# A change to a kernel

A Trainium2 kernel in raw Bass. Each change is traced through the code before it is run; then its result is given, and at the end why.

## The inputs

From the reference program:

~~~python
kernel_name = 'mk_sandwich_d1_jaxref_r4_37f604'
~~~

The reference program's inputs, by name, type and shape:

~~~text
L0_attn_x: float32 [4, 2048, 256]
L0_ffn_wqkv: float32 [2, 256, 1536]
L0_ffn_q_scale: float32 [2, 64]
L0_ffn_k_scale: float32 [2, 64]
L0_ffn_wo: float32 [2, 512, 256]
L0_ffn_ln_g: float32 [2, 256]
L0_ffn_ln_b: float32 [2, 256]
L0_ffn_w1: float32 [2, 256, 1364]
L0_ffn_b1: float32 [2, 1364]
L0_ffn_w2: float32 [2, 682, 256]
L0_ffn_b2: float32 [2, 256]
~~~

## The kernel

This version passes the check below. Parts that the changes do not touch are left out, as marked.

~~~python
from contextlib import ExitStack
import numpy as np
import concourse.bass as bass
import concourse.mybir as mybir
F32, F32R = mybir.dt.float32, mybir.dt.float32r
F16, BF16, I32 = mybir.dt.float16, mybir.dt.bfloat16, mybir.dt.int32
ALU = mybir.AluOpType
ACT = mybir.ActivationFunctionType
AX = mybir.AxisListType
RED_MAX = bass.bass_isa.ReduceOp.max
ds = bass.ds
P = 128
B, S, D = 4, 2048, 256
KD = D // P
WPB = S // P
NW = B * WPB
LAYERS, HEADS, DH = 2, 8, 64
INNER = HEADS * DH
HP = HEADS // 2
HID = int(D * 4 * 2 / 3)
HC = -(-HID // P)
HPAD = HC * P
EPS = 1e-5
QK_SCALE = 8.0
MASKED, ABOVE_ALL = 1e30, 3e38
EVEN_MASK, ODD_MASK = 3, 4
XS_SCALE = 2.0 ** 9
W1_TOP = 2.0 ** 13
NT = LAYERS * NW
BLOCKS_PER_BATCH = WPB + 1
STREAM_BLOCKS = NT + NT // WPB
SLOTS = 4
LAST_SLOT = NT + 5
FILL_GROUPS = 2
PARTS = ((0, 0), (0, 1), (1, 0))
HALVINGS = DH.bit_length() - 1
W1_BANKS = (0, 1, 6, 3, 4, 5)
def wait(eng, sem, count):
    if not (isinstance(count, int) and count <= 0):
        eng.wait_ge(sem, count)
def wait_apart(eng, sem, count, passed):
    if not (isinstance(count, int) and count <= 0):
        eng.wait_ge(sem, count)
        eng.sem_inc(passed, 1)
def stream_block(t):
    return t + t // WPB + 1
def phase_a(nc, x_in, ident_in, x2_dram, xs_dram, xp_dram):
# ... lines 48 to 58 left out
    with ExitStack() as ctx:
        def sb(name, shape, dt=F32):
            return ctx.enter_context(nc.sbuf_tensor("a_" + name, shape, dt))
        def sem(name):
            return ctx.enter_context(nc.semaphore("a_" + name))
# ... lines 64 to 68 left out
        E = sb("E", [P, 2, WPB, S], F16)
# ... lines 70 to 89 left out
        ps = ctx.enter_context(nc.psum_tensor("a_ps", [P, 8, 512], F32))
# ... lines 91 to 158 left out
            def norm(g):
                pool.wait_ge(varn_ready, g + 1)
                nc.gpsimd.tensor_tensor(rstd_n[:], var_n[:], mhalf[:, 0:1], ALU.pow).then_inc(rstdn_ready, 1)
            def low_part(n, u):
                pool.wait_ge(xn_hi, n + 1)
                nc.gpsimd.tensor_tensor(xn_hl[:, u, 1, :], xn[:, ds(n % WPB, 1), :], xn_hl[:, u, 0, :], ALU.subtract).then_inc(xn_lo, 1)
# ... lines 165 to 181 left out
                def norms(i, u, more):
                    g = b * WPB + i
                    pool.wait_ge(varc_ready, g + 1)
                    nc.gpsimd.tensor_tensor(pow_c[:], var_c[:], mhalf[:, 0:1], ALU.pow).then_inc(powc, 1)
                    pool.wait_ge(powc, g + 1)
                    nc.gpsimd.tensor_tensor(rstd_c[:], pow_c[:], unscale[:], ALU.mult).then_inc(rstdc_ready, 1)
                    if more:
                        norm(g + 1)
                    pool.wait_ge(varx_ready, g + 1)
                    nc.gpsimd.tensor_tensor(rstd_x[:], var_x[:], mhalf[:, 0:1], ALU.pow).then_inc(rstdx_ready, 1)
                    if more:
                        low_part(g + 1 + WPB, 1 - u)
# ... lines 194 to 201 left out
        def _(dve):
            dve.wait_ge(consts_in, 16)
            nc.vector.tensor_copy(ident[:], ident_f[:]).then_inc(consts, 1)
            def prep_stats(g):
                tile = xn[:, ds(g % WPB, 1), :]
                nc.vector.bn_stats(st_n[:], tile).then_inc(stn, 1)
                wait_apart(dve, stn, g + 1, passed_dve)
                nc.vector.bn_aggr(mv_n[:], st_n[:]).then_inc(mvn, 1)
                dve.wait_ge(mvn, g + 1)
                nc.vector.tensor_scalar(var_n[:], mv_n[:, 1:2], EPS, None, ALU.add).then_inc(varn_ready, 1)
            def normalise(n, u, mean, rstd):
                tile = xn[:, ds(n % WPB, 1), :]
                nc.vector.tensor_scalar(tile, tile, mean, rstd, ALU.subtract, ALU.mult).then_inc(xn_ready, 1)
                dve.wait_ge(xn_ready, n + 1)
                wait(dve, trans_done, n - 1)
                nc.vector.tensor_scalar(xn_hl[:, u, 0, :], tile, 1.0, None, ALU.mult).then_inc(xn_hi, 1)
# ... lines 218 to 228 left out
            with dve.Fori(0, B) as b:
                def row_max(j):
                    g = b * WPB + j
                    u = j % 2
                    for part in range(2):
                        dve.wait_ge(scores_done, 2 * g + part + 1)
                        banks = ds(chunks * u + part * (chunks - 1), 1 if part else chunks - 1)
                        nc.vector.tensor_reduce(negmax_part[:, ds(u, 1), part], ps[:, banks, :].rearrange("p c n -> p (c n)"),
                                                AX.X, ALU.max, negate=True).then_inc(part_max, 1)
                    dve.wait_ge(part_max, 2 * g + 2)
                    nc.vector.tensor_tensor(negmax[:, ds(u, 1)], negmax_part[:, ds(u, 1), 0], negmax_part[:, ds(u, 1), 1], ALU.min).then_inc(max_ready, 1)
                def low_part(j):
                    g = b * WPB + j
                    u = j % 2
                    dve.wait_ge(e_full, e_full_start + 2 * g + 2)
                    nc.vector.tensor_scalar(colsum_s[:, ds(u, 1)], colsum[:, ds(u, 1), 0], colsum[:, ds(u, 1), 1], 1.0 / XS_SCALE,
                                            ALU.add, ALU.mult).then_inc(sum_scaled, 1)
                    nc.vector.tensor_tensor(E[:, 1, ds(j, 1), :], e32[:], E[:, 0, ds(j, 1), :], ALU.subtract).then_inc(e_lo, 1)
                    dve.wait_ge(sum_scaled, g + 1)
                    dve.wait_ge(xs_full, xs_full_start + g - 1)
                    nc.vector.reciprocal(inv_sum[:, ds(u, 1)], colsum_s[:, ds(u, 1)]).then_inc(inv_ready, 1)
# ... lines 250 to 254 left out
                def next_stats(i):
                    g = b * WPB + i
                    if isinstance(i, int) and i % (WPB // loads) == 0:
                        wait_apart(dve, x_loaded, x_loaded_start + 16 * (b * loads + i // (WPB // loads) + 1), passed_dve)
                    prep_stats(g)
                def next_norm(i, u):
                    g = b * WPB + i
                    dve.wait_ge(rstdn_ready, g + 1)
                    normalise(g + WPB, u, mv_n[:, 0:1], rstd_n[:])
                def finish(i, bank, more):
# ... lines 265 to 290 left out
                    dve.wait_ge(xo_out[u], 16 * (g // 2) + 16)
                    nc.vector.tensor_scalar(xo[:, u, :], x2[:, u, :], mv_x[:, 0:1], rstd_x[:], ALU.subtract, ALU.mult).then_inc(xo_ready, 1)
                next_stats(0)
                next_norm(0, 0)
# ... lines 295 to 302 left out
        def _(act):
            def keep_transposed(n, u):
                act.wait_ge(trans_done, n + 1)
                nc.scalar.copy(xnT[:, :, :, ds((n % WPB) * P, P)], ps_tr[u]).then_inc(xnT_ready, 1)
            with act.Fori(0, WPB // 2) as h:
                for u in range(2):
                    keep_transposed(2 * h + u, u)
            with act.Fori(0, B) as b:
                with act.Fori(0, WPB // 2) as h:
                    for u in range(2):
# ... lines 313 to 315 left out
                        act.wait_ge(max_ready, g + 1)
                        nc.scalar.activation(E[:, 0, ds(j, 1), :], scores, ACT.Exp, bias=negmax[:, u:u + 1]).then_inc(e_hi, 1)
                        act.wait_ge(e_lo, e_lo_start + g)
                        for half in range(2):
# ... lines 320 to 326 left out
        def _(pe):
            def transposes(n, u):
                pe.wait_ge(xn_lo, n + 1)
                wait(pe, xnT_ready, n - 1)
                for part in range(2):
                    for k in range(KD):
                        last = nc.tensor.transpose(ps_tr[u][:, part, k, :], xn_hl[:, u, part, k * P:(k + 1) * P], ident[:])
                last.then_inc(trans_done, 1)
            pe.wait_ge(consts, 1)
            for n in range(2):
# ... lines 337 to 340 left out
            with pe.Fori(0, B) as b:
                with pe.Fori(0, WPB // 2) as h:
                    for u in range(2):
                        g = b * WPB + 2 * h + u
                        rows = ds((2 * h + u) * P, P)
                        for n in range(chunks):
# ... lines 347 to 353 left out
                            if n >= chunks - 2:
                                last.then_inc(scores_done, 1)
                def products(i, bank, j):
                    for a, c in ((0, 0), (0, 1), (1, 0)):
                        last = nc.tensor.matmul(ps[:, bank, 0:D], E[:, a, j, ds(i * P, P)], xs[:, c, j, :],
                                                start=(j == 0 and a == 0 and c == 0), stop=(j == WPB - 1 and a == 1))
                    if j == WPB - 1:
                        last.then_inc(ctx_done, 1)
                def context(i, bank):
                    pe.wait_ge(ctx_free, b * WPB + i + 1)
                    for j in range(WPB):
                        products(i, bank, j)
# ... lines 366 to 385 left out
def in_range(t):
    return not isinstance(t, int) or 0 <= t < NT
def slots(eng, run):
    per_layer = NW // SLOTS
    done = 0
    for l in range(LAYERS):
        first = l * per_layer + FILL_GROUPS
        end = min((l + 1) * per_layer, NT // SLOTS - 1)
        for s in range(done, first * SLOTS):
            run(s, s % SLOTS, s // 2, lambda t: t // NW)
        with eng.Fori(first, end) as i:
            for r in range(SLOTS):
                run(SLOTS * i + r, r, SLOTS // 2 * i + r // 2, lambda t: l)
        done = end * SLOTS
    for s in range(done, LAST_SLOT + 1):
        run(s, s % SLOTS, s // 2, lambda t: t // NW)
def phase_b(nc, w, consts, x2_dram, xs_dram, xp_dram, rot_dram, out):
# ... lines 403 to 409 left out
    HALF = D // 2
    with ExitStack() as keep:
        def sb(name, shape, dt=F32):
            return keep.enter_context(nc.sbuf_tensor("b_" + name, shape, dt))
# ... lines 414 to 424 left out
        ps = keep.enter_context(nc.psum_tensor("b_ps", [P, 8, 512], F32))
        with ExitStack() as ctx:
            def sb(name, shape, dt=F32):
                return ctx.enter_context(nc.sbuf_tensor("p_" + name, shape, dt))
            def sem(name):
                return ctx.enter_context(nc.semaphore("p_" + name))
# ... lines 431 to 449 left out
            def _(sp):
                sp.dma_start(wqkv_f[:].rearrange("p l k n -> p (l k) n"), w["wqkv"].rearrange("l (k p) n -> p (l k) n", p=P)).then_inc(loaded_qkv, 16)
                sp.wait_ge(cleared, 3)
                for l in range(LAYERS):
                    for half in range(2):
                        sp.dma_start(w1_f[:, l, :, half * HPAD:half * HPAD + HID],
                                     w["w1"][l, :, half * HID:(half + 1) * HID].rearrange("(k p) n -> p k n", p=P)).then_inc(loaded_w1, 16)
                        b1_half = w["b1"][l, half * HID:(half + 1) * HID]
                        sp.dma_start(b1_f[:, l, half, 0:full], b1_half[0:full * P].rearrange("(c p) -> p c", p=P), allow_slow_non_contiguous=True).then_inc(loaded_w1, 16)
                        sp.dma_start(b1_f[0:rest, l, half, full:HC], b1_half[full * P:HID].rearrange("(p c) -> p c", c=1), allow_slow_non_contiguous=True).then_inc(loaded_w1, 16)
                    sp.dma_start(w2[:, l, 0:full, :], w["w2"][l, 0:full * P, :].rearrange("(c p) d -> p c d", p=P)).then_inc(loaded_w1, 16)
                sp.dma_start(b2[:], w["b2"].partition_broadcast(P)).then_inc(loaded_wo, 16)
                sp.dma_start(lg[:], w["ln_g"].rearrange("l (k p) -> p l k", p=P), allow_slow_non_contiguous=True).then_inc(loaded, 16)
                sp.dma_start(lb[:], w["ln_b"].rearrange("l (k p) -> p l k", p=P), allow_slow_non_contiguous=True).then_inc(loaded, 16)
                sp.dma_start(w2[0:rest, :, full, :], w["w2"][:, full * P:HID, :].rearrange("l p d -> p l d")).then_inc(loaded, 16)
                sp.dma_start(ident_f[:], consts["ident"]).then_inc(loaded, 16)
# ... lines 466 to 469 left out
                for n, name in enumerate(("q_scale", "k_scale")):
                    half = DH // 2
                    sp.dma_start(head_scale[:, n, 0], w[name].partition_broadcast(P)).then_inc(loaded_rot, 16)
                    sp.dma_start(head_scale[:, n, 1, :, 0:half], w[name][:, half:DH].partition_broadcast(P)).then_inc(loaded_rot, 16)
                    sp.dma_start(head_scale[:, n, 1, :, half:DH], w[name][:, 0:half].partition_broadcast(P)).then_inc(loaded_rot, 16)
                sp.dma_start(wo_f[:].rearrange("p l h d -> p (l h) d"), w["wo"].rearrange("l (h p) d -> p (l h) d", p=P)).then_inc(loaded_wo, 16)
                sp.wait_ge(loaded_wo, 32)
# ... lines 477 to 481 left out
            def _(pool):
                nc.gpsimd.memset(w1_f[:, :, :, HID:HPAD], 0.0).then_inc(cleared, 1)
                nc.gpsimd.memset(w1_f[:, :, :, HPAD + HID:2 * HPAD], 0.0)
                nc.gpsimd.memset(b1_f[:, :, :, full:HC], 0.0).then_inc(cleared, 1)
                nc.gpsimd.memset(w2[:, :, full, :], 0.0).then_inc(cleared, 1)
                nc.gpsimd.memset(mhalf[:], -0.5).then_inc(cleared, 1)
                pool.wait_ge(cleared, 4)
                pool.wait_ge(top_ready, LAYERS)
                nc.gpsimd.partition_all_reduce(top_all[:], top[:], P, RED_MAX).then_inc(top_shared, 1)
                pool.wait_ge(top_shared, 1)
            @block.tensor
            def _(pe):
                pe.wait_ge(loaded_w1, 16 * DMAS_W1)
                pe.wait_ge(loaded, 16 * DMAS)
                pe.wait_ge(cleared, 4)
                for l in range(LAYERS):
                    for c in range(2 * HC):
                        for k in range(KD):
                            last = nc.tensor.matmul(ps[:, l, c:c + 1], w1_f[:, l, k, c * P:(c + 1) * P], lb[:, l, k:k + 1], start=(k == 0), stop=(k == KD - 1))
                last.then_inc(bias_done, 1)
            @block.scalar
            def _(act):
                act.wait_ge(loaded_qkv, 16)
                for l in range(LAYERS):
                    nc.scalar.copy(wqkv[:, l, 0], wqkv_f[:, l]).then_inc(qkv_hi, 1)
                act.wait_ge(loaded_wo, 32)
                for l in range(LAYERS):
                    nc.scalar.copy(wo[:, l, 0], wo_f[:, l]).then_inc(wo_hi, 1)
            @block.vector
            def _(dve):
# ... lines 512 to 519 left out
                for l in range(LAYERS):
                    nc.vector.tensor_reduce(top[:, l:l + 1], w1_f[:, l].rearrange("p k n -> p (k n)"), AX.X, ALU.max, apply_absolute_value=True).then_inc(top_ready, 1)
                for l in range(LAYERS):
                    dve.wait_ge(qkv_hi, l + 1)
# ... lines 524 to 527 left out
                for n in range(4):
                    for l in range(LAYERS):
                        windows = rot_all[:, n, l * WPB:(l + 1) * WPB, :]
                        nc.vector.tensor_tensor(windows, windows, head_scale[:, n // 2, n % 2, l:l + 1, :].to_broadcast([P, WPB, DH]), ALU.mult).then_inc(rot_scaled, 1)
                dve.wait_ge(top_shared, 1)
                nc.vector.tensor_scalar(top_min[:], top_all[:], 1e-30, None, ALU.max).then_inc(step, 1)
# ... lines 534 to 547 left out
                    nc.vector.tensor_scalar(w2[:, l], w2[:, l], w1_unit[:, l:l + 1], None, ALU.mult)
                    nc.vector.tensor_tensor(b1g[:, l, :], ps[:, l, HC:2 * HC], b1_f[:, l, 1, :], ALU.add)
                    nc.vector.tensor_tensor(b1_f[:, l, 0, :], ps[:, l, 0:HC], b1_f[:, l, 0, :], ALU.add).then_inc(bias_added, 1)
                    dve.wait_ge(bias_added, l + 1)
                    nc.vector.tensor_scalar(b1a[:, l, :], b1_f[:, l, 0, :], w1_scale[:, l:l + 1], None, ALU.mult)
        with ExitStack() as ctx:
            def sb(name, shape, dt=F32):
                return ctx.enter_context(nc.sbuf_tensor("b_" + name, shape, dt))
            def sem(name):
                return ctx.enter_context(nc.semaphore("b_" + name))
            rot = sb("rot", [P, 2, 4, DH])
            hx = sb("hx", [P, 2, D])
            xr = sb("xr", [P, 2, D])
            hT_hi, hT_lo = sb("hT_hi", [P, KD, P], F32R), sb("hT_lo", [P, KD, P], F32R)
            v = sb("v", [P, 4, INNER])
            kT = sb("kT", [P, 2, HEADS, 2 * P], F32R)
            sq = sb("sq", [P, 2 * HEADS, DH])
            ss_min = sb("ss_min", [P, 2 * HEADS])
            rn = sb("rn", [P, 2, 2 * HEADS])
            t1, t2 = sb("t1", [P, 2, INNER]), sb("t2", [P, 2, INNER])
            qr, kr = sb("qr", [P, INNER]), sb("kr", [P, INNER])
            qT = sb("qT", [P, 2, HP, P], F32R)
            negmax = sb("negmax", [P, HEADS])
            mask_now = sb("mask_now", [P, 2 * P], BF16)
            probs = sb("probs", [P, HEADS, 2 * P])
            rowsum, rinv = sb("rowsum", [P, HEADS]), sb("rinv", [P, HEADS])
            probsT = sb("probsT", [P, HP, 512])
            oT = sb("oT", [P, 2, HP, P], F32R)
            xp = sb("xp", [P, 2, D])
            xb = sb("xb", [P, 4, D])
            h2 = sb("h2", [P, 2, D])
            st2, mv2, var2, rstd2 = sb("st2", [P, 6]), sb("mv2", [P, 2]), sb("var2", [P, 1]), sb("rstd2", [P, 1])
            xh, xh_hl = sb("xh", [P, D]), sb("xh_hl", [P, 2, D], F16)
            h2T = sb("h2T", [P, 2, KD, 2 * P], F16)
            gl = sb("gl", [P, 2, 2 * P])
            hid = sb("hid", [P, HC, 2 * P])
            xpp = sb("xpp", [P, 2, D])
            stf, mvf = sb("stf", [P, 2, 6]), sb("mvf", [P, 2, 2])
            varf, rstdf = sb("varf", [P, 2]), sb("rstdf", [P, 2])
            x2 = sb("x2", [P, 2, D])
            fin = sb("fin", [P, 2, D])
            rot_loaded, passed_dve, passed_sp = sem("rot_loaded"), sem("passed_dve"), sem("passed_sp")
            hx_loaded, xr_loaded, h2_loaded, x2_loaded = (sem(n) for n in ("hx_loaded", "xr_loaded", "h2_loaded", "x2_loaded"))
            xp_stored, xpp_stored, fin_stored = (sem(n) for n in ("xp_stored", "xpp_stored", "fin_stored"))
            hT_done, hT_hi_kept, hT_lo_kept = (sem(n) for n in ("hT_done", "hT_hi_kept", "hT_lo_kept"))
            v_done, q_done, k_done, v_kept = (sem(n) for n in ("v_done", "q_done", "k_done", "v_kept"))
            q_sq, k_sq = sem("q_sq"), sem("k_sq")
            q_terms, k_terms = sem("q_terms"), sem("k_terms")
            ss_halved, ss_ready, rn_ready = sem("ss_halved"), sem("ss_ready"), sem("rn_ready")
            qr_ready, kr_sum, kr_ready = sem("qr_ready"), sem("kr_sum"), sem("kr_ready")
            kT_done, qT_done, kT_hi, kT_lo, qT_hi, qT_lo = (sem(n) for n in (
                "kT_done", "qT_done", "kT_hi", "kT_lo", "qT_hi", "qT_lo"))
            scores_done, mask_ready = sem("scores_done"), sem("mask_ready")
            scores_kept, exp_done = sem("scores_kept"), sem("exp_done")
            rinv_ready, probs_ready = sem("rinv_ready"), sem("probs_ready")
            pT_done, pT_kept = sem("pT_done"), sem("pT_kept")
            pv_done, oT_hi, oT_lo, wo_done, xp_ready, xb_ready = (sem(n) for n in ("pv_done", "oT_hi", "oT_lo", "wo_done", "xp_ready", "xb_ready"))
            st2_ready, mv2_ready, var2_ready, rstd2_ready = (sem(n) for n in ("st2_ready", "mv2_ready", "var2_ready", "rstd2_ready"))
            xh_ready, xh_hi, xh_lo, h2T_done, h2T_kept = (sem(n) for n in ("xh_ready", "xh_hi", "xh_lo", "h2T_done", "h2T_kept"))
            w1_done, gelu_done, hid_ready = sem("w1_done"), sem("gelu_done"), sem("hid_ready")
            w2_done, xpp_ready = sem("w2_done"), sem("xpp_ready")
            stf_ready, mvf_ready, varf_ready = sem("stf_ready"), sem("mvf_ready"), sem("varf_ready")
            rstdf_ready, xf_ready, fin_ready = sem("rstdf_ready"), sem("xf_ready"), sem("fin_ready")
            ps_h2T = ps[:, 7, 0:D].bitcast(F16).rearrange("p (a k n) -> p a k n", a=2, k=KD)
            vk_cleared = sem("vk_cleared")
            block = ctx.enter_context(nc.Block())
            def by_head(ap):
                return ap.rearrange("p (h d) -> p h d", d=DH)
            def by_pair(ap):
                return ap.rearrange("p (h n) -> p h n", h=HP)
            @block.sync
            def _(sp):
                def load_hx(t, parity):
                    n = stream_block(t)
                    sp.dma_start(hx[:, parity, 0:HALF], xs_v[:, ds(n, 1), 0:HALF]).then_inc(hx_loaded, 16)
                    sp.dma_start(hx[:, parity, HALF:D], xs_prev[:, ds(n - 1, 1), HALF:D]).then_inc(hx_loaded, 16)
                def load_rot(t, parity):
                    sp.dma_start(rot[:, parity], rot_v[:, ds((t // NW) * WPB + t % WPB, 1), :]).then_inc(rot_loaded, 16)
                load_hx(0, 0)
                load_rot(0, 0)
                def run(s, r, pairs, layer):
                    j = pairs - 3
                    f = j - NW // 2
                    if r % 2 == 0 and in_range(2 * j) and layer(2 * j) == 0:
# ... lines 632 to 667 left out
            def _(pe):
                def transpose_hx(t, r):
                    pe.wait_ge(hx_loaded, 32 * (t + 1))
                    wait(pe, h2T_kept, t - 3)
                    for k in range(KD):
                        last = nc.tensor.transpose(ps[:, 7, k * P:(k + 1) * P], hx[:, r % 2, k * P:(k + 1) * P], ident_f[:])
                    last.then_inc(hT_done, 1)
                def transpose_h2(t):
                    if in_range(t):
                        pe.wait_ge(xh_hi, t + 1)
                        pe.wait_ge(xh_lo, t + 1)
                        if in_range(t + 1):
                            pe.wait_ge(oT_lo, t + 2)
                        else:
                            pe.wait_ge(h2T_kept, t)
                        for part in range(2):
                            for k in range(KD):
                                last = nc.tensor.transpose(ps_h2T[:, part, k, :], xh_hl[:, part, k * P:(k + 1) * P], ident_h[:])
                        last.then_inc(h2T_done, 1)
                def run(s, r, pairs, layer):
                    t = s - 1
                    if in_range(t):
                        pe.wait_ge(kr_ready, t + 1)
                        wait(pe, scores_kept, HEADS * t)
                        if r % 2 == 1:
                            wait(pe, hid_ready, HC * (pairs - 2) + W1_BANKS.index(6) + 1)
                        for p in range(HP):
                            last = nc.tensor.transpose(ps[:, 6, p * P:(p + 1) * P], kr[:, p * P:(p + 1) * P], ident_f[:])
                        last.then_inc(kT_done, 1)
                        pe.wait_ge(qr_ready, t + 1)
                        pe.wait_ge(v_kept, t + 1)
                        wait(pe, xp_ready, s - 2)
                        for p in range(HP):
                            last = nc.tensor.transpose(ps[:, 2, p * P:(p + 1) * P], qr[:, p * P:(p + 1) * P], ident_f[:])
                        last.then_inc(qT_done, 1)
                    if in_range(s):
                        pe.wait_ge(hT_hi_kept, s + 1)
                        pe.wait_ge(hT_lo_kept, s + 1)
                        for bank, done in ((0, q_done), (1, k_done), (2, v_done)):
                            if bank == 2:
                                wait(pe, qT_lo, s)
                            else:
                                wait(pe, (q_terms, k_terms)[bank], 3 * s)
                                if r % 2 == 1:
                                    wait(pe, hid_ready, HC * (pairs - 2) + bank + 1)
                            for k in range(KD):
                                for a, hT, part in ((0, hT_hi, 0), (1, hT_hi, 1), (2, hT_lo, 0)):
                                    last = nc.tensor.matmul(ps[:, bank, :], hT[:, k, :],
                                                            wqkv[:, ds(layer(s), 1), part, k, bank * INNER:(bank + 1) * INNER],
                                                            start=(k == 0 and a == 0), stop=(k == KD - 1 and a == 2))
                            last.then_inc(done, 1)
                    t = s - 2
                    if in_range(t):
                        if r % 2 == 0:
                            wait(pe, xpp_ready, s - 4)
                        else:
                            wait(pe, hid_ready, HC * (pairs - 1))
                        for p in range(HP):
                            if p == HP - 1 and in_range(s - 1):
                                pe.wait_ge(kT_lo, 2 * s)
                            pe.wait_ge(probs_ready, HEADS * t + 2 * p + 2)
                            for n in range(4):
                                last = nc.tensor.transpose(ps[:, 3 + p, n * P:(n + 1) * P],
                                                           probs[:, 2 * p + n // 2, (n % 2) * P:(n % 2 + 1) * P], ident_f[:])
                            last.then_inc(pT_done, 1)
                        pe.wait_ge(v_kept, t + 1)
                        if not in_range(s):
                            pe.wait_ge(h2T_kept, s - 3)
                        for p in range(HP):
                            pe.wait_ge(pT_kept, HP * t + p + 1)
                            for c in range(2):
                                window = (r - 2 - (r + c) % 2) % 4
                                for h in range(2):
                                    last = nc.tensor.matmul(ps[h * DH:(h + 1) * DH, 7, p * P:(p + 1) * P],
                                                            v[:, window, (2 * p + h) * DH:(2 * p + h + 1) * DH],
                                                            probsT[:, p, (2 * h + c) * P:(2 * h + c + 1) * P],
                                                            start=(c == 0), stop=(c == 1))
                        last.then_inc(pv_done, 1)
                    t = s - 1
                    if in_range(t):
                        pe.wait_ge(kT_lo, 2 * (t + 1))
                        pe.wait_ge(qT_lo, t + 1)
                        for p in range(HP):
                            if p == HP // 2:
                                transpose_h2(s - 3)
                            for h in range(2):
                                for a, (qp, kp) in enumerate(PARTS):
                                    last = nc.tensor.matmul(ps[:, 3 + p, h * 2 * P:(h + 1) * 2 * P], qT[:, qp, p, :], kT[:, kp, 2 * p + h, :],
                                                            start=(a == 0), stop=(a == 2))
                            last.then_inc(scores_done, 1)
                    else:
                        transpose_h2(s - 3)
                    t = s - 2
                    if in_range(t):
                        pe.wait_ge(oT_lo, t + 1)
                        if in_range(s):
                            pe.wait_ge(v_kept, s + 1)
                        else:
                            pe.wait_ge(xp_ready, s - 2)
                        for p in range(HP):
                            for a, (op, wp) in enumerate(PARTS):
                                last = nc.tensor.matmul(ps[:, 2, 0:D], oT[:, op, p, :], wo[:, ds(layer(t), 1), wp, p, :],
                                                        start=(p == 0 and a == 0), stop=(p == HP - 1 and a == 2))
                        last.then_inc(wo_done, 1)
                    if in_range(s + 1):
                        transpose_hx(s + 1, r + 1)
                    j = pairs - 2
                    if r % 2 == 0 and in_range(2 * j):
# ... lines 776 to 778 left out
                        for c, bank in enumerate(W1_BANKS):
                            if bank < 2 and in_range(s):
                                pe.wait_ge((q_terms, k_terms)[bank], 3 * (s + 1))
                            if bank > 2 and in_range(s - 1):
                                pe.wait_ge(scores_kept, HEADS * (s - 1) + 2 * (bank - 3) + 2)
                            for half in range(2):
                                for k in range(KD):
                                    for a, (wp, hp) in enumerate(PARTS):
                                        first = half * HPAD + c * P
                                        last = nc.tensor.matmul(ps[:, bank, half * 2 * P:(half + 1) * 2 * P],
                                                                w1[:, ds(layer(2 * j), 1), wp, k, first:first + P], h2T[:, hp, k, :],
                                                                start=(k == 0 and a == 0), stop=(k == KD - 1 and a == 2))
                            last.then_inc(w1_done, 1)
                    if r % 2 == 1 and in_range(2 * j):
                        pe.wait_ge(hid_ready, HC * (j + 1))
                        if in_range(s - 1):
                            pe.wait_ge(scores_kept, HEADS * (s - 1) + 2)
                        for n in range(2):
                            for c in range(HC):
                                last = nc.tensor.matmul(ps[:, 3, n * D:(n + 1) * D], hid[:, c, n * P:(n + 1) * P], w2[:, ds(layer(2 * j), 1), c, :],
                                                        start=(c == 0), stop=(c == HC - 1))
                        last.then_inc(w2_done, 1)
                transpose_hx(0, 0)
                slots(pe, run)
            @block.scalar
            def _(act):
                def keep_hT(t):
                    act.wait_ge(hT_done, t + 1)
                    wait(act, k_done, t)
                    nc.scalar.copy(hT_hi[:], ps[:, 7, 0:D].rearrange("p (k n) -> p k n", k=KD)).then_inc(hT_hi_kept, 1)
                def keep_h2T(t, r, pairs):
                    if in_range(t):
                        act.wait_ge(h2T_done, t + 1)
                        if r % 2 == 1:
                            wait(act, w1_done, HC * (pairs - 1))
                        n = (r - 3) % 2
                        nc.scalar.copy(h2T[:, :, :, n * P:(n + 1) * P], ps_h2T).then_inc(h2T_kept, 1)
                def run(s, r, pairs, layer):
                    t = s - 1
                    if in_range(t):
                        act.wait_ge(kT_done, t + 1)
                        wait(act, scores_done, HP * t)
                        par = (r - 1) % 2
                        for h in range(2):
                            rows = slice(h * DH, (h + 1) * DH)
                            nc.scalar.copy(kT[rows, 0, h::2, par * P:(par + 1) * P], by_pair(ps[rows, 6, :])).then_inc(kT_hi, 1)
                        act.wait_ge(qT_done, t + 1)
                        nc.scalar.copy(qT[:, 0], by_pair(ps[:, 2, :])).then_inc(qT_hi, 1)
                    if in_range(s):
                        wait(act, ss_ready, s)
                        act.wait_ge(q_done, s + 1)
                        nc.scalar.activation(sq[:, 0:HEADS, :], by_head(ps[:, 0, :]), ACT.Square).then_inc(q_sq, 1)
                        act.wait_ge(k_done, s + 1)
                        nc.scalar.activation(sq[:, HEADS:2 * HEADS, :], by_head(ps[:, 1, :]), ACT.Square).then_inc(k_sq, 1)
                        act.wait_ge(v_done, s + 1)
                        wait(act, pv_done, s - 2)
                        nc.scalar.copy(v[:, r, :], ps[:, 2, :]).then_inc(v_kept, 1)
                    t = s - 2
                    if in_range(t):
                        wait(act, pv_done, t)
                        for p in range(HP):
                            act.wait_ge(pT_done, HP * t + p + 1)
                            nc.scalar.copy(probsT[:, p, :], ps[:, 3 + p, :]).then_inc(pT_kept, 1)
                        act.wait_ge(pv_done, t + 1)
                        wait(act, wo_done, t)
                        nc.scalar.copy(oT[:, 0], by_pair(ps[:, 7, :])).then_inc(oT_hi, 1)
                    t = s - 1
                    if in_range(t):
                        for p in range(HP):
                            if p == HP // 2:
                                keep_h2T(s - 3, r, pairs)
                            for h in range(2 * p, 2 * p + 2):
                                act.wait_ge(scores_kept, HEADS * t + h + 1)
                                nc.scalar.activation(probs[:, h, :], probs[:, h, :], ACT.Exp, bias=negmax[:, h:h + 1], scale=-1.0,
                                                     accum_out=rowsum[:, h:h + 1]).then_inc(exp_done, 1)
                    else:
                        keep_h2T(s - 3, r, pairs)
                    if in_range(s + 1):
                        keep_hT(s + 1)
                    j = pairs - 2
                    if r % 2 == 0 and in_range(2 * j):
                        for c, bank in enumerate(W1_BANKS):
                            wait(act, hid_ready, HC * j + c - 1)
                            act.wait_ge(w1_done, HC * j + c + 1)
                            nc.scalar.activation(gl[:, c % 2, :], ps[:, bank, 2 * P:4 * P], ACT.Gelu,
                                                 bias=b1g[:, ds(layer(2 * j), 1), c], scale=w1_unit[:, ds(layer(2 * j), 1)]).then_inc(gelu_done, 1)
                act.wait_ge(vk_cleared, 2)
                keep_hT(0)
                slots(act, run)
            @block.vector
            def _(dve):
                def keep_hT(t):
                    dve.wait_ge(hT_hi_kept, t + 1)
                    nc.vector.tensor_tensor(hT_lo[:], ps[:, 7, 0:D].rearrange("p (k n) -> p k n", k=KD), hT_hi[:], ALU.subtract).then_inc(hT_lo_kept, 1)
                def rotate(s, r, n, squared, terms, used):
                    if in_range(s):
                        dve.wait_ge(rot_loaded, 16 * (s + 1))
                        dve.wait_ge(squared, s + 1)
                        wait(dve, used, s)
                        x = by_head(ps[:, n, :])
                        half = DH // 2
                        def factor(which, lo, hi):
                            return rot[:, r % 2, which:which + 1, lo:hi].to_broadcast([P, HEADS, hi - lo])
                        t2_h = by_head(t2[:, n, :])
                        nc.vector.tensor_tensor(by_head(t1[:, n, :]), x, factor(2 * n, 0, DH), ALU.mult).then_inc(terms, 1)
                        nc.vector.tensor_tensor(t2_h[:, :, 0:half], x[:, :, half:DH], factor(2 * n + 1, 0, half), ALU.mult).then_inc(terms, 1)
                        nc.vector.tensor_tensor(t2_h[:, :, half:DH], x[:, :, 0:half], factor(2 * n + 1, half, DH), ALU.mult).then_inc(terms, 1)
                def floor_norms(s):
                    if in_range(s):
                        dve.wait_ge(ss_halved, HALVINGS * (s + 1))
                        wait(dve, rn_ready, s)
                        nc.vector.tensor_scalar(ss_min[:], sq[:, :, 0], 1e-24, None, ALU.max).then_inc(ss_ready, 1)
                def layer_output(j, r, layer):
                    if r % 2 == 0 and in_range(2 * j):
                        dve.wait_ge(w2_done, j + 1)
                        if layer(2 * j) == 0:
                            wait(dve, xpp_stored, 16 * j)
                        else:
                            dve.wait_ge(xpp_stored, 16 * (NW // 2))
                        for n in range(2):
                            dve.wait_ge(xb_ready, 2 * j + n + 1)
                            nc.vector.tensor_tensor(xpp[:, n, :], ps[:, 3, n * D:(n + 1) * D], xb[:, (r - 6 + n) % 4, :], ALU.add).then_inc(xpp_ready, 1)
                def output_stats(j, r, layer):
                    f = j - NW // 2
                    if r % 2 == 0 and in_range(2 * j) and layer(2 * j) == 1:
                        for n in range(2):
                            dve.wait_ge(xpp_ready, 2 * j + n + 1)
                            nc.vector.bn_stats(stf[:, n, :], xpp[:, n, :]).then_inc(stf_ready, 1)
                        for n in range(2):
                            wait_apart(dve, stf_ready, 2 * f + n + 1, passed_dve)
                            nc.vector.bn_aggr(mvf[:, n, :], stf[:, n, :]).then_inc(mvf_ready, 1)
                        dve.wait_ge(mvf_ready, 2 * f + 2)
                        nc.vector.tensor_scalar(varf[:], mvf[:, :, 1], EPS, None, ALU.add).then_inc(varf_ready, 1)
                def output_norm(j, r, layer):
                    f = j - NW // 2
                    if r % 2 == 0 and in_range(2 * j) and layer(2 * j) == 1:
                        dve.wait_ge(rstdf_ready, f + 1)
                        wait(dve, fin_stored, 16 * f)
                        for n in range(2):
                            nc.vector.tensor_scalar(fin[:, n, :], xpp[:, n, :], mvf[:, n, 0:1], rstdf[:, n:n + 1],
                                                    ALU.subtract, ALU.mult).then_inc(xf_ready, 1)
                def oT_low(t):
                    if in_range(t):
                        dve.wait_ge(oT_hi, t + 1)
                        nc.vector.tensor_tensor(oT[:, 1], by_pair(ps[:, 7, :]), oT[:, 0], ALU.subtract).then_inc(oT_lo, 1)
                def run(s, r, pairs, layer):
                    t = s - 1
                    if in_range(t):
                        par = (r - 1) % 2
                        for h in range(2):
                            rows = slice(h * DH, (h + 1) * DH)
                            at = (rows, slice(h, HEADS, 2), slice(par * P, (par + 1) * P))
                            dve.wait_ge(kT_hi, 2 * t + h + 1)
                            nc.vector.tensor_tensor(kT[at[0], 1, at[1], at[2]], by_pair(ps[rows, 6, :]), kT[at[0], 0, at[1], at[2]],
                                                    ALU.subtract).then_inc(kT_lo, 1)
                        dve.wait_ge(qT_hi, t + 1)
                        nc.vector.tensor_tensor(qT[:, 1], by_pair(ps[:, 2, :]), qT[:, 0], ALU.subtract).then_inc(qT_lo, 1)
                    layer_output(pairs - 3, r, layer)
                    t = s - 3
                    if in_range(t):
                        dve.wait_ge(h2_loaded, 32 * (t + 1))
                        nc.vector.bn_stats(st2[:], h2[:, (r - 3) % 2, :]).then_inc(st2_ready, 1)
                        wait_apart(dve, st2_ready, t + 1, passed_dve)
                        nc.vector.bn_aggr(mv2[:], st2[:]).then_inc(mv2_ready, 1)
                        dve.wait_ge(mv2_ready, t + 1)
                        nc.vector.tensor_scalar(var2[:], mv2[:, 1:2], EPS, None, ALU.add).then_inc(var2_ready, 1)
                    rotate(s, r, 0, q_sq, q_terms, qr_ready)
                    t = s - 3
                    if in_range(t):
                        dve.wait_ge(rstd2_ready, t + 1)
                        wait(dve, xh_lo, t)
                        nc.vector.tensor_scalar(xh[:], h2[:, (r - 3) % 2, :], mv2[:, 0:1], rstd2[:], ALU.subtract, ALU.mult).then_inc(xh_ready, 1)
                        dve.wait_ge(xh_ready, t + 1)
                        wait(dve, h2T_done, t)
# ... lines 953 to 956 left out
                    if in_range(t):
                        dve.wait_ge(rn_ready, t + 1)
                        which = mask_now[:] if r == 1 else mask[:, EVEN_MASK if r == 3 else ODD_MASK, :]
                        if r == 1:
                            dve.wait_ge(mask_ready, t // SLOTS + 1)
                        wait(dve, pT_done, HP * t)
                        for p in range(HP):
                            if p == HP - 1:
                                floor_norms(s)
                            wait_apart(dve, scores_done, HP * t + p + 1, passed_dve)
                            for h in range(2 * p, 2 * p + 2):
                                nc.vector.tensor_tensor_reduce(probs[:, h, :], ps[:, 3 + p, (h % 2) * 2 * P:(h % 2 + 1) * 2 * P], which,
# ... lines 969 to 972 left out
                    def normalise(p):
                        t = s - 1
                        if in_range(t):
                            dve.wait_ge(exp_done, HEADS * t + 2 * p + 2)
                            nc.vector.reciprocal(rinv[:, 2 * p:2 * p + 2], rowsum[:, 2 * p:2 * p + 2]).then_inc(rinv_ready, 1)
                            dve.wait_ge(rinv_ready, HP * t + p + 1)
                            for h in range(2 * p, 2 * p + 2):
                                nc.vector.tensor_scalar(probs[:, h, :], probs[:, h, :], rinv[:, h:h + 1], None, ALU.mult).then_inc(probs_ready, 1)
# ... lines 981 to 1005 left out
            def _(pool):
                def run(s, r, pairs, layer):
                    if r == 0 and in_range(s):
                        wait(pool, scores_kept, HEADS * (s - 3))
                        nc.gpsimd.tensor_copy(mask_now[:], mask[:, ds((s // SLOTS) % (WPB // SLOTS), 1), :]).then_inc(mask_ready, 1)
                    t = s - 3
                    if in_range(t):
                        pool.wait_ge(var2_ready, t + 1)
                        nc.gpsimd.tensor_tensor(rstd2[:], var2[:], mhalf[:, 0:1], ALU.pow).then_inc(rstd2_ready, 1)
                        pool.wait_ge(xh_hi, t + 1)
                        nc.gpsimd.tensor_tensor(xh_hl[:, 1, :], xh[:], xh_hl[:, 0, :], ALU.subtract).then_inc(xh_lo, 1)
                    if in_range(s):
                        pool.wait_ge(q_terms, 3 * (s + 1))
# ... lines 1019 to 1028 left out
                        pool.wait_ge(ss_ready, s + 1)
                        wait(pool, scores_kept, HEADS * (s - 1))
                        nc.gpsimd.tensor_tensor(rn[:, r % 2, :], ss_min[:], mhalf[:], ALU.pow).then_inc(rn_ready, 1)
                    j = pairs - 3
# ... lines 1033 to 1036 left out
                    if in_range(s):
# ... lines 1038 to 1040 left out
                        nc.gpsimd.tensor_tensor(by_head(kr[:]), by_head(t1[:, 1, :]),
                                                rn[:, r % 2, HEADS:2 * HEADS].unsqueeze(2).to_broadcast([P, HEADS, DH]), ALU.mult).then_inc(kr_ready, 1)
                    t = s - 2
                    if in_range(t):
                        pool.wait_ge(xp_ready, t + 1)
                        wait(pool, xpp_ready, t - 3)
                        nc.gpsimd.tensor_tensor(xb[:, (r - 2) % 4, :], xp[:, r % 2, :], b2[:, ds(layer(t), 1), :], ALU.add).then_inc(xb_ready, 1)
                    j = pairs - 3
                    f = j - NW // 2
                    if r % 2 == 0 and in_range(2 * j) and layer(2 * j) == 1:
                        pool.wait_ge(xf_ready, 2 * f + 2)
                        pool.wait_ge(x2_loaded, 16 * (f + 1))
                        nc.gpsimd.tensor_tensor(fin[:], fin[:], x2[:], ALU.add).then_inc(fin_ready, 1)
                nc.gpsimd.memset(v[:], 0.0).then_inc(vk_cleared, 1)
                nc.gpsimd.memset(kT[:].bitcast(F32), 0.0).then_inc(vk_cleared, 1)
                slots(pool, run)
def build(nc, x, wqkv, q_scale, k_scale, wo, ln_g, ln_b, w1, b1, w2, b2, ident, rot, mask, out):
    x2_dram = nc.dram_tensor("x2_dram", [NW * P, D], F32).ap()
    xs_dram = nc.dram_tensor("xs_dram", [STREAM_BLOCKS * P, D], F32).ap()
    xp_dram = nc.dram_tensor("xp_dram", [STREAM_BLOCKS * P, D], F32).ap()
    rot_dram = nc.dram_tensor("rot_dram", [LAYERS * S, 4, DH], F32).ap()
    phase_a(nc, x, ident, x2_dram, xs_dram, xp_dram)
    weights = dict(wqkv=wqkv, q_scale=q_scale, k_scale=k_scale, wo=wo, ln_g=ln_g, ln_b=ln_b, w1=w1, b1=b1, w2=w2, b2=b2)
    phase_b(nc, weights, dict(ident=ident, rot=rot, mask=mask), x2_dram, xs_dram, xp_dram, rot_dram, out)
def rotary_tables():
    f = np.float32
    half = np.arange(0, DH, 2, dtype=f)
    inv_freq = f(1) / np.power(10000.0, (half / f(DH)).astype(np.float64)).astype(f)
    t = np.arange(S, dtype=f)
    freqs = t[:, None] * inv_freq[None, :]
    base = (half + f(0.4 * DH)) / f(1.4 * DH)
# ... lines 1072 to 1074 left out
    both = lambda lo, hi: np.concatenate([lo, hi], axis=1)
# ... lines 1076 to 1078 left out
def window_masks():
    i, j = np.arange(P)[:, None], np.arange(P)[None, :]
    own, before = np.where(j <= i, 0.0, MASKED), np.where(j >= i, 0.0, MASKED)
    none = np.full((P, P), MASKED)
    kinds = [(own, none)] + (WPB // SLOTS - 1) * [(own, before)] + [(before, own)]
    return np.stack([np.concatenate(kind, axis=1) for kind in kinds]).astype(np.float32)
_INS = ["L0_attn_x", "L0_ffn_wqkv", "L0_ffn_q_scale", "L0_ffn_k_scale", "L0_ffn_wo", "L0_ffn_ln_g", "L0_ffn_ln_b", "L0_ffn_w1", "L0_ffn_b1",
        "L0_ffn_w2", "L0_ffn_b2"]
def kernel(**inputs):
# ... lines 1088 to 1094 left out
    args = [nc.dram_tensor(name, a.shape, mybir.dt.from_np(a.dtype), kind="ExternalInput").ap() for name, a in arrays.items()]
    out = nc.dram_tensor("out_0_dram", (B, S, D), F32, kind="ExternalOutput").ap()
# ... lines 1097 to 1100 left out
~~~

## The check

Each version is built for the chip and then run in the instruction-level simulator with its race detector on. The run must end, and the outputs must be finite and agree with the reference within bounds. A version can fail by a data race, a semaphore race, a deadlock, NaN or inf, wrong values, a read of memory that it has not written, or a refusal by the build. The simulator fills memory that was never written with NaN and refuses most reads of bytes that still belong to an earlier tile.

## Change 1, to the kernel above

~~~diff
--- before.py
+++ after.py
@@ -560,13 +560,14 @@
             xr = sb("xr", [P, 2, D])
             hT_hi, hT_lo = sb("hT_hi", [P, KD, P], F32R), sb("hT_lo", [P, KD, P], F32R)
             v = sb("v", [P, 4, INNER])
-            kT = sb("kT", [P, 2, HEADS, 2 * P], F32R)
+            kT = sb("kT", [P, HEADS, 2 * P], F32R)
+            kT_low = sb("kT_low", [P, HP, 2 * P], F32R)
             sq = sb("sq", [P, 2 * HEADS, DH])
             ss_min = sb("ss_min", [P, 2 * HEADS])
             rn = sb("rn", [P, 2, 2 * HEADS])
             t1, t2 = sb("t1", [P, 2, INNER]), sb("t2", [P, 2, INNER])
             qr, kr = sb("qr", [P, INNER]), sb("kr", [P, INNER])
-            qT = sb("qT", [P, 2, HP, P], F32R)
+            qT = sb("qT", [P, HEADS, P], F32R)
             negmax = sb("negmax", [P, HEADS])
             mask_now = sb("mask_now", [P, 2 * P], BF16)
             probs = sb("probs", [P, HEADS, 2 * P])
@@ -597,6 +598,7 @@
             qr_ready, kr_sum, kr_ready = sem("qr_ready"), sem("kr_sum"), sem("kr_ready")
             kT_done, qT_done, kT_hi, kT_lo, qT_hi, qT_lo = (sem(n) for n in (
                 "kT_done", "qT_done", "kT_hi", "kT_lo", "qT_hi", "qT_lo"))
+            kT_both = sem("kT_both")
             scores_done, mask_ready = sem("scores_done"), sem("mask_ready")
             scores_kept, exp_done = sem("scores_kept"), sem("exp_done")
             rinv_ready, probs_ready = sem("rinv_ready"), sem("probs_ready")
@@ -613,6 +615,7 @@
             block = ctx.enter_context(nc.Block())
             def by_head(ap):
                 return ap.rearrange("p (h d) -> p h d", d=DH)
+            half_rows = [slice(h * DH, (h + 1) * DH) for h in range(2)]
             def by_pair(ap):
                 return ap.rearrange("p (h n) -> p h n", h=HP)
             @block.sync
@@ -705,7 +708,7 @@
                         pe.wait_ge(hT_lo_kept, s + 1)
                         for bank, done in ((0, q_done), (1, k_done), (2, v_done)):
                             if bank == 2:
-                                wait(pe, qT_lo, s)
+                                wait(pe, qT_lo, 2 * s)
                             else:
                                 wait(pe, (q_terms, k_terms)[bank], 3 * s)
                                 if r % 2 == 1:
@@ -746,14 +749,15 @@
                     t = s - 1
                     if in_range(t):
                         pe.wait_ge(kT_lo, 2 * (t + 1))
-                        pe.wait_ge(qT_lo, t + 1)
+                        pe.wait_ge(kT_both, 2 * (t + 1))
+                        pe.wait_ge(qT_lo, 2 * (t + 1))
                         for p in range(HP):
                             if p == HP // 2:
                                 transpose_h2(s - 3)
-                            for h in range(2):
-                                for a, (qp, kp) in enumerate(PARTS):
-                                    last = nc.tensor.matmul(ps[:, 3 + p, h * 2 * P:(h + 1) * 2 * P], qT[:, qp, p, :], kT[:, kp, 2 * p + h, :],
-                                                            start=(a == 0), stop=(a == 2))
+                            for h, rows in enumerate(half_rows):
+                                scores = ps[:, 3 + p, h * 2 * P:(h + 1) * 2 * P]
+                                nc.tensor.matmul(scores, qT[:, 2 * p + h, :], kT[:, 2 * p + h, :], start=True, stop=False)
+                                last = nc.tensor.matmul(scores, qT[rows, 2 * p + h, :], kT_low[rows, p, :], start=False, stop=True)
                             last.then_inc(scores_done, 1)
                     else:
                         transpose_h2(s - 3)
@@ -819,11 +823,14 @@
                         act.wait_ge(kT_done, t + 1)
                         wait(act, scores_done, HP * t)
                         par = (r - 1) % 2
-                        for h in range(2):
-                            rows = slice(h * DH, (h + 1) * DH)
-                            nc.scalar.copy(kT[rows, 0, h::2, par * P:(par + 1) * P], by_pair(ps[rows, 6, :])).then_inc(kT_hi, 1)
+                        for h, rows in enumerate(half_rows):
+                            nc.scalar.copy(kT[rows, h::2, par * P:(par + 1) * P], by_pair(ps[rows, 6, :])).then_inc(kT_hi, 1)
                         act.wait_ge(qT_done, t + 1)
-                        nc.scalar.copy(qT[:, 0], by_pair(ps[:, 2, :])).then_inc(qT_hi, 1)
+                        for h, rows in enumerate(half_rows):
+                            nc.scalar.copy(qT[rows, h::2, :], by_pair(ps[rows, 2, :])).then_inc(qT_hi, 1)
+                        for h, rows in enumerate(half_rows):
+                            act.wait_ge(kT_hi, 2 * t + h + 1)
+                            nc.scalar.copy(kT[half_rows[1 - h], h::2, par * P:(par + 1) * P], kT[rows, h::2, par * P:(par + 1) * P]).then_inc(kT_both, 1)
                     if in_range(s):
                         wait(act, ss_ready, s)
                         act.wait_ge(q_done, s + 1)
@@ -862,7 +869,7 @@
                             act.wait_ge(w1_done, HC * j + c + 1)
                             nc.scalar.activation(gl[:, c % 2, :], ps[:, bank, 2 * P:4 * P], ACT.Gelu,
                                                  bias=b1g[:, ds(layer(2 * j), 1), c], scale=w1_unit[:, ds(layer(2 * j), 1)]).then_inc(gelu_done, 1)
-                act.wait_ge(vk_cleared, 2)
+                act.wait_ge(vk_cleared, 3)
                 keep_hT(0)
                 slots(act, run)
             @block.vector
@@ -925,14 +932,13 @@
                     t = s - 1
                     if in_range(t):
                         par = (r - 1) % 2
-                        for h in range(2):
-                            rows = slice(h * DH, (h + 1) * DH)
-                            at = (rows, slice(h, HEADS, 2), slice(par * P, (par + 1) * P))
+                        for h, rows in enumerate(half_rows):
                             dve.wait_ge(kT_hi, 2 * t + h + 1)
-                            nc.vector.tensor_tensor(kT[at[0], 1, at[1], at[2]], by_pair(ps[rows, 6, :]), kT[at[0], 0, at[1], at[2]],
+                            nc.vector.tensor_tensor(kT_low[rows, :, par * P:(par + 1) * P], by_pair(ps[rows, 6, :]), kT[rows, h::2, par * P:(par + 1) * P],
                                                     ALU.subtract).then_inc(kT_lo, 1)
-                        dve.wait_ge(qT_hi, t + 1)
-                        nc.vector.tensor_tensor(qT[:, 1], by_pair(ps[:, 2, :]), qT[:, 0], ALU.subtract).then_inc(qT_lo, 1)
+                        for h, rows in enumerate(half_rows):
+                            dve.wait_ge(qT_hi, 2 * t + h + 1)
+                            nc.vector.tensor_tensor(qT[half_rows[1 - h], h::2, :], by_pair(ps[rows, 2, :]), qT[rows, h::2, :], ALU.subtract).then_inc(qT_lo, 1)
                     layer_output(pairs - 3, r, layer)
                     t = s - 3
                     if in_range(t):
@@ -1053,6 +1059,7 @@
                         nc.gpsimd.tensor_tensor(fin[:], fin[:], x2[:], ALU.add).then_inc(fin_ready, 1)
                 nc.gpsimd.memset(v[:], 0.0).then_inc(vk_cleared, 1)
                 nc.gpsimd.memset(kT[:].bitcast(F32), 0.0).then_inc(vk_cleared, 1)
+                nc.gpsimd.memset(kT_low[:].bitcast(F32), 0.0).then_inc(vk_cleared, 1)
                 slots(pool, run)
 def build(nc, x, wqkv, q_scale, k_scale, wo, ln_g, ln_b, w1, b1, w2, b2, ident, rot, mask, out):
     x2_dram = nc.dram_tensor("x2_dram", [NW * P, D], F32).ap()
~~~

### Trace

1. The hunks in order.
- Allocations: `kT` becomes `[P, 8, 256]`, new `kT_low` `[P, 4, 256]`, `qT` becomes `[P, 8, 128]`, all F32R.
- New semaphore `kT_both`; `half_rows` = rows 0:64 and 64:128.
- PE, before the bank 2 projection: `wait(pe, qT_lo, 2 * s)`.
- PE, scores into banks 3 to 6: waits on `kT_both` and `qT_lo` at `2 * (t + 1)`; two matmuls per head, K=128 then K=64.
- ACT: two `kT` copies from bank 6, two `qT` copies from bank 2, two SBUF copies across the halves that increment `kT_both`.
- ACT start: `vk_cleared` wait 2 becomes 3.
- DVE: `kT_low` from bank 6; `qT` low parts written to the other half, `qT_lo` twice per window.
- Pool: third memset, on `kT_low`.

2. Space. Per partition `kT` falls from 16384 to 8192 bytes, `kT_low` adds 4096, `qT` stays 4096. The total shrinks by 4096 bytes.

3. Values. Transpose p puts head 2p on rows 0:64 and head 2p+1 on rows 64:128. For head 2p+h, `qT[rows]` holds q_hi and `qT[half_rows[1 - h]]` holds q_lo. `kT` holds k_hi on both halves after the cross copy. The K=128 matmul gives q_hi·k_hi + q_lo·k_hi. The second reads `qT[rows, 2 * p + h, :]` and `kT_low[rows, p, :]` and adds q_hi·k_lo. These are the three products of `PARTS`. Shapes `[64, 4, 128]` agree on each copy and subtract.

4. Counts. `qT_hi` and `qT_lo` now rise by 2 per window. At s=1 (t=0) DVE waits `qT_hi` 1, then 2; PE waits `qT_lo` 2 before bank 2 and 2 before scores. At s=65 (t=64) DVE waits 129 and 130, PE waits 130. At the last window t=127, PE waits 256 on `kT_lo`, `kT_both` and `qT_lo`, and each reaches 256. `kT_hi` and `kT_lo` are unchanged at 2 per window, so `pe.wait_ge(kT_lo, 2 * s)` still fits. No count is unreachable. The lines of `run` that are left out cannot be checked for other uses of these semaphores.

5. First reads. At t=0, par=0, the scores read all 256 columns, and columns 128:256 of `kT` and `kT_low` come only from the memsets. `act.wait_ge(vk_cleared, 3)` covers all three. DVE writes `kT_low` after `kT_hi`, which follows that ACT wait, and PE reads after `kT_lo`. `qT` is written in full each window: ACT one half, DVE the other. Nothing unwritten is read.

6. Overwrites against the previous scores. ACT waits `wait(act, scores_done, HP * t)`, 4 at t=1, before it writes `kT` or `qT`. DVE's writes of `kT_low` and `qT` follow `kT_hi` and `qT_hi`, so they inherit that order. The cross copy reads `kT[rows]` behind `act.wait_ge(kT_hi, 2 * t + h + 1)` and writes `kT[half_rows[1 - h], h::2]`; DVE reads `kT[rows, h::2]` only, which the cross copy of either h never writes.

7. ACT and DVE in bank 2 together? DVE h=0 reads `ps[0:64, 2]` once `qT_hi` is 2t+1, while ACT h=1 reads `ps[64:128, 2]`. The Trainium skill, PSUM — Partial Sum Buffer, states that different quadrants of one bank can be accessed by two engines at once. Quadrants 0-1 and 2-3 are disjoint, and DVE h=1 waits for 2t+2. The next PE write of bank 2 waits `qT_lo` at 2s. Bank 6 follows the same split, with its PE write behind `kT_lo`.

8. Operands across partitions. The DVE subtract has one PSUM input and one SBUF input, both starting at `rows`, and only the output starts in the other half. It is not an instruction with two SBUF inputs in different quadrants. Whether the builder accepts a 64-partition output shifted by 64 on DVE and ACT, the Trainium skill does not say. This is a possible refusal that the code cannot settle.

9. Accumulation bits. In bank 3+p the order is h=0 `start=True`, h=0 accumulate, h=1 `start=True`, h=1 accumulate. The second start clears the bits of the bank after group h=0 has finished, and data is untouched. Each group writes all 128 partitions. The sums are right if the writes do not overlap in time.

10. Do they overlap? For p=0, t=0 the four matmuls into bank 3 are:
- K=128, rows 0:128, columns 0:256.
- K=64, operands at partition 0, columns 0:256.
- K=128, columns 256:512.
- K=64, operands at partition 64, columns 256:512.

The Trainium skill, TensorE: Matmul & The Clock Gate, states that the row tile follows from the operands' start partition and that matmuls on distinct row groups run concurrently. So the second matmul is row tile (0,0) and the fourth is row tile (64,0) of the 64-row tiling mode. Both write bank 3 on all four quadrants, since M=128.

11. What orders those two? The second matmul carries no increment, and no wait stands between the h=0 and h=1 iterations. The only increment is `last.then_inc(scores_done, 1)` after both. The Trainium skill, PSUM — Partial Sum Buffer, states that different row tiles cannot access one bank at the same time, that software has to synchronise them, and that two such writes of one tiling mode into one bank and quadrant raise the collision. It also states that matmuls start and complete in program order, but that order does not exclude overlap. The K=128 matmul between them uses every row group and may in practice separate them on the array; no semaphore does. The earlier code had only K=128 matmuls here, so this pair is new. It recurs for every p and every window, first at s=1 in bank 3.

12. Remaining places. `transpose_h2(s - 3)` at p=2 keeps its own waits and writes bank 7. The removed PE loop carried no waits. ACT's new copies precede `wait(act, ss_ready, s)` and touch nothing the Square reads. No cycle appears: `kT_both` depends only on `kT_hi`, and PE reaches its wait after the transposes that ACT needs.

13. Weighing. Counts, first reads, overwrites and values close. Two items stay open. A build refusal for the shifted outputs or the K=64 F32R operand at partition 64 would come first, but it rests on unstated builder behaviour. The unsynchronised pair of row tiles (0,0) and (64,0) in banks 3 to 6 is present on every schedule and rests on a stated rule, with the intervening full matmul as the one mitigating fact. If the detector takes that matmul as separating them, the version should pass. The forecast is a PSUM bank conflict between the two K=64 matmuls at the first scores step, reported as a data race.

Verdict before the run: it fails with a data race (chance of passing: 42 in 100).

### Result

The version failed with a data race.

~~~text
PsumBankConflict: PSUM bank conflict (core 0): PE WRITE(b_ps) and the earlier PE WRITE(b_ps) both use PSUM bank 3, partitions 0-31, and nothing orders them: the earlier instruction is PE instruction #5026 and engine PE is only synchronized with PE instructions through #5006. PSUM collision: two Tensor Engine matmuls from different row tiles (stationary operands at SBUF partitions 0 and 64, tiling mode 64x128) write the same PSUM bank quadrant (partitions 0-127 and 0-127) without ordering. The PE array runs different row tiles of one tiling mode concurrently; on trn2 this is NRT error 1004 (PSUM_COLLISION) at 4 or more fp32 columns per matmul and silently wrong sums at 1-2 columns.
Prior Instruction I-4225 :  PE Matmult out=[dt.float32@b_ps_set+1536:[[4096, 128], [1, 256]]] in=[dt.float32r@b_kT_low_set:[[1024, 64], [1, 256]], dt.float32r@b_qT_set:[[1024, 64], [1, 128]]] start_tensor_calc=False stop_tensor_calc=True tile_size=(64, 128) tile_position=(0, 0) 
Current Instruction I-4227 :  PE Matmult out=[dt.float32@b_ps_set+1792:[[4096, 128], [1, 256]]] in=[dt.float32r@b_kT_low_set+65536:[[1024, 64], [1, 256]], dt.float32r@b_qT_set+65664:[[1024, 64], [1, 128]]] start_tensor_calc=False stop_tensor_calc=True tile_size=(64, 128) tile_position=(64, 0)  update:S[b_scores_done]++1
~~~

## Trying a fix

Steps 10 and 11 found this. I-4225 and I-4227 are the h=0 and h=1 `kT_low` matmuls of p=0, tiles (0, 0) and (64, 0), in bank 3. A PE wait on I-4225's completion must precede I-4227; every p needs one.

~~~diff
--- before.py
+++ after.py
@@ -599,5 +599,5 @@
             kT_done, qT_done, kT_hi, kT_lo, qT_hi, qT_lo = (sem(n) for n in (
                 "kT_done", "qT_done", "kT_hi", "kT_lo", "qT_hi", "qT_lo"))
-            kT_both = sem("kT_both")
+            kT_both, low_done = sem("kT_both"), sem("low_done")
             scores_done, mask_ready = sem("scores_done"), sem("mask_ready")
             scores_kept, exp_done = sem("scores_kept"), sem("exp_done")
@@ -757,6 +757,10 @@
                             for h, rows in enumerate(half_rows):
                                 scores = ps[:, 3 + p, h * 2 * P:(h + 1) * 2 * P]
+                                if h == 1:
+                                    pe.wait_ge(low_done, HP * t + p + 1)
                                 nc.tensor.matmul(scores, qT[:, 2 * p + h, :], kT[:, 2 * p + h, :], start=True, stop=False)
                                 last = nc.tensor.matmul(scores, qT[rows, 2 * p + h, :], kT_low[rows, p, :], start=False, stop=True)
+                                if h == 0:
+                                    last.then_inc(low_done, 1)
                             last.then_inc(scores_done, 1)
                     else:
~~~

`low_done` rises once per p, four per window, so the wait at `HP * t + p + 1` is met by the matmul just issued and cannot deadlock. Between windows, `scores_done`, the ACT copies and `kT_lo` already order the last (64, 0) write before the next (0, 0) write. One semaphore is added and no tile space. Later windows and the numeric comparison never ran, so a hidden fault there is the main risk; passing is likely. Chance of passing: 87 in 100.

The patched version passed the check.

The pass bears out one PE wait per p as enough for the checker, in all windows; the patched version was not run on a chip. It cures the fault and keeps the change's layout and both matmuls per head. The wait stands before the h=1 K=128 matmul, one instruction earlier than the row tiles need. No other printed place needs it.

## Why change 1 failed

The deciding rule comes from the Trainium skill, PSUM — Partial Sum Buffer: different row tiles must not access one bank at once, and software must synchronise them. The original kernel used only K=128 operands here, so it had no row tiles.

Overlapping writes of 256 columns would raise error 1004 on a chip, but no run here shows whether the full-array matmul between them would prevent the overlap there.

The trace in hindsight. The forecast was right. Step 11 decided it, on the tile positions found in step 10. Step 12 goes too far in saying that `kT_both` depends only on `kT_hi`: the copies that raise it also stand behind `act.wait_ge(qT_done, t + 1)` in ACT's program order. Its conclusion of no cycle holds, since PE issues those transposes before its wait on `kT_both`. The doubt in steps 11 and 13 about the intervening K=128 matmul is settled for the checker: it gives no order. The refusal doubted in steps 8 and 13 did not come: the kernel was built and ran, and the patched version keeps both the shifted outputs and the K=64 operands at partition 64. Step 4 left open the uses of the semaphores in the left-out lines of `run`; the patched version keeps those counts and passed.

To carry over. When a change slices matmul operands to fewer than 128 partitions with different start partitions, check whether two such matmuls of one tiling mode write the same PSUM bank and quadrant with no semaphore wait or explicit drain between them. Program order, even with a full K=128 matmul in between, does not satisfy the checker.
